# A change to a kernel

A Trainium2 kernel in raw Bass. Each change is traced through the code before it is run; then its result is given, and at the end why.

## The inputs

From the reference program:

~~~python
kernel_name = 'mk_prb_d1_jaxref_r8_6e9a6e'
~~~

The reference program's inputs, by name, type and shape:

~~~text
L0_attn_x: float32 [16, 256, 256]
L0_attn_wq: float32 [256, 256]
L0_attn_wk: float32 [256, 256]
L0_attn_wv: float32 [256, 256]
L0_attn_wo: float32 [256, 256]
L0_attn_fq1_w: float32 [16, 16]
L0_attn_fq1_b: float32 [16]
L0_attn_fq2_w: float32 [16, 16]
L0_attn_fq2_b: float32 [16]
L0_attn_fk1_w: float32 [16, 16]
L0_attn_fk1_b: float32 [16]
L0_attn_fk2_w: float32 [16, 16]
L0_attn_fk2_b: float32 [16]
L0_attn_norm_w: float32 [16]
L0_ffn_router_w: float32 [8, 256]
L0_ffn_gate_w: float32 [8, 512, 256]
L0_ffn_up_w: float32 [8, 512, 256]
L0_ffn_down_w: float32 [8, 256, 512]
~~~

## The kernel

This version passes the check below. Parts that the changes do not touch are left out, as marked.

~~~python
from contextlib import ExitStack
import concourse.bass as bass
from concourse import mybir
from concourse.alu_op_type import AluOpType as ALU
F32 = mybir.dt.float32
F32R = mybir.dt.float32r
BF16 = mybir.dt.bfloat16
I32 = mybir.dt.int32
U32 = mybir.dt.uint32
ACT = mybir.ActivationFunctionType
X_AXIS = mybir.AxisListType.X
P = 128
NT = 4096
D = 256
KC = D // P
BLK = 512
NBLK = NT // BLK
TT = BLK // P
DK = 16
HH = P // DK
PAIRS = HH // 2
NE = 8
NI = 512
IC = NI // P
TOP_P = 0.9
LN_EPS = 1e-5
RMS_EPS = 1e-5
AUG = D + NE
# ... lines 29 to 34 stand in the diff
NGROUP = 2 * 2 * PAIRS
NS = 2
LAG = 2
DMA = 16
def group(i):
    return i // (2 * PAIRS), i // PAIRS % 2, i % PAIRS
class Chain:
    def __init__(self, eng, sem, base=None):
        self.eng, self.sem, self.base, self.n = eng, sem, base, 0
    def link(self, ins):
        ins.then_inc(self.sem, 1)
        self.n += 1
        self.eng.wait_ge(self.sem, self.n if self.base is None else self.base + self.n)
class TileCounts:
    def __init__(self, eng, n_tiles):
        self.eng, self.n_tiles = eng, n_tiles
        self.present = eng.alloc_register("tiles_of_expert")
        self.following = eng.alloc_register("tiles_of_next")
# ... lines 53 to 62 stand in the diff
    ctx = ExitStack()
    with ctx:
        def sb(name, shape, dt=F32):
            return ctx.enter_context(nc.sbuf_tensor(name, shape, dt))
        def ps(name, shape, dt=F32):
            return ctx.enter_context(nc.psum_tensor(name, shape, dt))
        def sem(name):
# ... lines 70 to 72 left out
        table = nc.dram_tensor("gather_table", [NT, AUG], F32, kind="Internal").ap()
# ... lines 74 to 78 left out
        before = sb("before", [P, P], BF16)
        ones_bf = sb("ones_bf", [P, P], BF16)
        lo_iota = sb("lo_iota", [P, P])
        hi_iota = sb("hi_iota", [P, NT // P])
# ... lines 83 to 89 left out
        wqk_hi = sb("wqk_hi", [P, 4, KC, D], F32R)
        wqk_lo = sb("wqk_lo", [P, 4, KC, D], F32R)
        wvr_hi = sb("wvr_hi", [P, KC, AUG], F32R)
        wvr_lo = sb("wvr_lo", [P, KC, AUG], F32R)
        wo_hi = sb("wo_hi", [P, KC, D], F32R)
        wo_lo = sb("wo_lo", [P, KC, D], F32R)
        feat = sb("feat", [P, 4, P])
        w_raw = sb("w_raw", [P, WE])
        w_hi = [sb(f"w_hi{i}", [P, WE], F32R) for i in range(2)]
        w_lo = [sb(f"w_lo{i}", [P, WE], F32R) for i in range(2)]
# ... lines 100 to 102 left out
        idx_acc = sb("idx_acc", [P, NE, 2, NT // P])
        idx_all = sb("idx_all", [P, NE * (NT // P)], U32)
        n_tiles = sb("n_tiles", [1, NE + 1], I32)
# ... lines 106 to 108 left out
        xa = sb1("xa", [P, TT, D])
# ... lines 110 to 118 left out
        xna = sb1("xna", [P, TT, AUG])
# ... lines 120 to 132 left out
        on = sb1("on", [P, 2, BLK])
        on_hi = sb1("on_hi", [P, 2, BLK], F32R)
        on_lo = sb1("on_lo", [P, 2, BLK], F32R)
        xr = sb1("xr", [P, TT, D])
        yout = sb1("yout", [P, TT, D])
# ... lines 138 to 152 left out
        oh_hi = sb1("oh_hi", [P, TT * NE, NT // P])
        oh_rhs = sb1("oh_rhs", [P, TT * NE, 2, NT // P], BF16)
# ... lines 155 to 158 left out
        idx_f = sb2("idx_f", [P, NE, NT // P])
        cnt_i = sb2("cnt_i", [1, NE], I32)
        xg = sb2("xg", [P, SUB, AUG])
        g_idx = sb2("g_idx", [P, SUB], U32)
        s_idx = sb2("s_idx", [P, SUB], U32)
        gT_hi = sb2("gT_hi", [P, KC, FT], F32R)
        gT_lo = sb2("gT_lo", [P, KC, FT], F32R)
        sg = sb2("sg", [P, IC, FT])
        h = sb2("h", [P, IC, FT])
        h_hi = sb2("h_hi", [P, IC, FT], F32R)
        h_lo = sb2("h_lo", [P, IC, FT], F32R)
        ybuf = sb2("ybuf", [P, SUB, D])
        w_tok = sb2("w_tok", [P, (NE * MAX_TILES + 1) * SUB * NE])
        A = [ps(f"A{i}", [P, 512]) for i in range(4)]
        S = [ps(f"S{i}", [P, 512]) for i in range(2)]
# ... lines 174 to 179 left out
        ms_bank = A[1]
        xt_banks = [A[2], A[0]]
        scores_banks = S
        O = [ps(f"O{i}", [P, 512]) for i in range(2)]
        names = ("small_in vo_in natural masks counts feat_ok fused_ps fused_ok split_ok setup_dve setup_act "
                 "x_in xn_ok xt_ps xhi_ok xlo_ok lg_ok proj_ps t2_ok qk_ok v_ps v_ok kf_ok kt_ps kt_ok kv_ps kv_ok "
                 "s_ps s_ok pv_ps sq_ok ms_ps ro_ok var_ok rs0_ok ln_x_ok ln_o_ok on_ok onhi_ok onlo_ok wo_ps xr_in yout_free y_ok "
# ... lines 187 to 193 stand in the diff
         s_ps, s_ok, pv_ps, sq_ok, ms_ps, ro_ok, var_ok, rs0_ok, ln_x_ok, ln_o_ok, on_ok, onhi_ok, onlo_ok, wo_ps, xr_in, yout_free, y_ok,
# ... lines 195 to 201 stand in the diff
        down0 = 2 * KC * NI
        def bank_gu(ic):
            return (A[1], A[2], A[3], S[0])[ic]
        block = ctx.enter_context(nc.Block())
        @block.sync
        def _(sp):
            sp.dma_start(xa[:, :, :], x_blk[0]).then_inc(x_in, DMA)
            sp.dma_start(smalls[:, :], small).then_inc(small_in, DMA)
            sp.dma_start(nat, wqk_nat).then_inc(natural, DMA)
            sp.dma_start(wvr_raw, wvr).then_inc(vo_in, DMA)
            sp.dma_start(wo_raw, wo).then_inc(vo_in, DMA)
            sp.wait_ge(split_ok, 2)
            sp.dma_start(w_raw[:, :], wffn[0]).then_inc(w_in, DMA)
            sp.wait_ge(xn_ok, 1)
            sp.dma_start(xa[:, :, :], x_blk[1]).then_inc(x_in, DMA)
            def first_half(s, first, more):
                if not first:
                    sp.wait_ge(y_ok, 2 * s)
                    sp.dma_start(xr[:, :, :], x_blk[s - 1]).then_inc(xr_in, DMA)
                sp.wait_ge(w_ok, s + 1)
                sp.dma_start(table_blk[s], xna[:, :, :]).then_inc(table_in, DMA)
                if not first:
                    sp.wait_ge(y_ok, 2 * s + 2)
                    sp.dma_start(out_blk[s - 1], yout[:, :, :]).then_inc(yout_free, DMA)
                if more:
                    sp.wait_ge(xn_ok, s + 2)
# ... lines 228 to 234 stand in the diff
            first_half(NBLK - 2, False, False)
            first_half(NBLK - 1, False, False)
            sp.wait_ge(y_ok, 2 * NBLK)
            sp.dma_start(xr[:, :, :], x_blk[NBLK - 1]).then_inc(xr_in, DMA)
# ... lines 239 to 245 stand in the diff
            g = nc.gpsimd
            g.memset(ident[:, :], 0.0).then_inc(pool_step, 1)
            g.memset(head_mask[:, :, :], 1.0).then_inc(pool_step, 1)
            g.memset(causal[:, :], 1.0).then_inc(pool_step, 1)
            g.memset(before[:, :], 1.0).then_inc(pool_step, 1)
            g.memset(lower_e[:, :, :], 1.0).then_inc(pool_step, 1)
            pool.wait_ge(pool_step, 5)
# ... lines 253 to 266 left out
            g.tensor_scalar(head_mean[:, :], head_mask[:, :, :].rearrange("p h d -> p (h d)"), 1.0 / DK, None,
                            ALU.mult).then_inc(masks, 1)
# ... lines 269 to 271 left out
            g.iota(hi_iota[:, :], pattern=[[P, NT // P]], base=0, channel_multiplier=0,
                   allow_small_or_imprecise_dtypes=True)
            g.iota(part[:, :], pattern=[[0, 1]], base=0, channel_multiplier=1, allow_small_or_imprecise_dtypes=True)
            g.iota(from_end[:, :], pattern=[[-P, TT]], base=NT - 1, channel_multiplier=-1,
# ... lines 276 to 281 left out
            g.memset(yout[:, 0, 0:1], 0.0).then_inc(yout_free, DMA)
            def first_keys(s, half):
# ... lines 284 to 286 left out
                g.tensor_tensor(kf[:, half, :, :], first[0], first[1], ALU.add).then_inc(kf_ok, 1)
            def outputs_low(s, half):
                pool.wait_ge(onhi_ok, 2 * s + half + 1)
                g.tensor_tensor(on_lo[:, half, :], on[:, half, :], on_hi[:, half, :].bitcast(F32),
                                ALU.subtract).then_inc(onlo_ok, 1)
            def low_piece(par, c0):
                whi = w_hi[par][:, bass.ds(c0, PW)]
# ... lines 294 to 303 stand in the diff
                    pool.wait_ge(yout_free, 2 * DMA)
                    g.iota(s_idx[:, :], pattern=[[P, SUB]], base=0, channel_multiplier=1).then_inc(pool_step, 1)
# ... lines 306 to 312 stand in the diff
                    outputs_low(s - 1, 1)
                first_keys(s, 1)
                if last:
                    for piece in range(PIECES):
                        pool.wait_ge(whi_ok, piece + 1)
                        low_piece(0, piece * PW)
# ... lines 319 to 325 left out
            with pool.Fori(0, NBLK - 2) as s:
# ... lines 327 to 334 left out
            step = pool.alloc_register("pool_steps")
            pool.reg_mov(step, 13)
            def link(ins):
                ins.then_inc(pool_step, 1)
                pool.wait_ge(pool_step, pool.snap(step) + 1)
                pool.reg_add(step, step, 1)
                pool.sem_inc(pool_gate, 1)
            pool.wait_ge(tab_ok, 1)
            pool.wait_ge(table_in, DMA * NBLK)
# ... lines 344 to 351 stand in the diff
                n = pool.snap(done)
                pool.wait_ge(xg_free, n + 1)
                pool.wait_ge(wt_ok, n + 1)
                pool.sem_inc(pool_gate, 1)
                link(g.tensor_copy(g_idx[:, :], idx_all[:, bass.ds(col, SUB)]))
                for sub in range(SUB):
                    pool.indirect_dma_start(
# ... lines 359 to 415 stand in the diff
            a.preload_act_table_set("natural_log_exp_and_others")
            def token_rstd(s):
                act.wait_ge(var_ok, s + 1)
                a.activation(ln_x[:, :], var_eps[:, :], ACT.Ln).then_inc(ln_x_ok, 1)
                act.wait_ge(ln_x_ok, s + 1)
                a.activation(rstd_x[:, :], ln_x[:, :], ACT.Exp, scale=-0.5).then_inc(rs0_ok, 1)
            def head_rstd(s, half):
# ... lines 423 to 425 left out
                a.activation(rstd_o[:, half, :], ln_o[:, half, :], ACT.Exp, scale=-0.5).then_inc(ro_ok, 1)
            def heads_hi(s, half):
                act.wait_ge(on_ok, 2 * s + half + 1)
                a.activation(on_hi[:, half, :], on[:, half, :], ACT.Copy).then_inc(onhi_ok, 1)
            def front(s, banks=xt_banks):
                for c in range(KC):
                    act.wait_ge(xt_ps, KC * s + c + 1)
                    a.activation(xT_hi[:, c, :], banks[c][:, :], ACT.Copy).then_inc(xhi_ok, 1)
            def one_hot_tokens(s):
                act.wait_ge(slot_ok, s + 1)
                a.activation(oh_rhs[:, :, 0, :], oh_hi[:, :, :], ACT.Copy, scale=part[:, 0:1])
                for t in range(TT):
                    e = slice(t * NE, (t + 1) * NE)
                    last = a.activation(oh_rhs[:, e, 1, :], oh_hi[:, e, :], ACT.Copy, scale=tile_no[:, t:t + 1])
                last.then_inc(oh_ok, 1)
            def keys2(s, half):
                act.wait_ge(proj_ps, 4 * s + (1, 4)[half])
                for par in range(2):
                    a.activation(t2k[:, half, par, :], k_banks[half][1][:, :], ACT.Identity, bias=parity_b[:, par:par + 1],
                                 scale=parity[:, par:par + 1]).then_inc(t2_ok, 1)
            def queries2(s, half):
                act.wait_ge(proj_ps, 4 * s + half + 2)
                a.activation(t2q[:, half, :], q_banks[half][1][:, :], ACT.Identity, bias=bq2[:, 0:1],
                             scale=DK ** -0.5).then_inc(t2_ok, 1)
            def high_piece(par, c0):
                a.activation(w_hi[par][:, bass.ds(c0, PW)], w_raw[:, bass.ds(c0, PW)], ACT.Copy).then_inc(whi_ok, 1)
            def values_out(s, t):
                act.wait_ge(v_ps, TT * s + (1, 3, 2, 4)[t])
                a.activation(vz[:, t, :, 0:4:3, :], values_banks[t][:, 0:D].rearrange("p (g e d) -> p g e d", e=2, d=DK),
                             ACT.Copy).then_inc(v_ok, 1)
            def keys_by_token(s, half):
                act.wait_ge(kt_ps, 2 * s + half + 1)
                a.activation(k_tok[:, half, :, :].rearrange("p b m -> p (b m)"), kt_banks[half][:, 0:2 * P],
                             ACT.Copy).then_inc(kt_ok, 1)
            def squares(s, half):
                act.wait_ge(pv_ps, NGROUP * s + NGROUP // 2 * (half + 1))
                a.activation(sq[:, half, :], O[half][:, :], ACT.Square).then_inc(sq_ok, 1)
            def first_half(s, first, last):
# ... lines 464 to 481 left out
                if last:
                    act.wait_ge(w_in, DMA)
                    for piece in range(PIECES):
                        high_piece(0, piece * PW)
# ... lines 486 to 496 left out
            for f in range(4):
# ... lines 498 to 500 left out
                a.activation(wqk_hi[:, f, :, :].rearrange("p c n -> p (c n)"), A[f][:, :], ACT.Copy).then_inc(setup_act, 1)
# ... lines 502 to 506 left out
            with act.Fori(0, NBLK - 2) as s:
                second_half(s, False)
                first_half(s + 1, False, False)
            second_half(NBLK - 2, False)
            first_half(NBLK - 1, False, True)
            second_half(NBLK - 1, True)
            squares(NBLK - 1, 1)
            head_rstd(NBLK - 1, 1)
            heads_hi(NBLK - 1, 1)
            one_hot_tokens(NBLK - 1)
# ... lines 517 to 569 stand in the diff
            chain_reg = dve.alloc_register("dve_base")
            dve.reg_mov(chain_reg, 0)
            def norm_stats(s, chain):
                dve.wait_ge(x_in, DMA * s + DMA)
                for t in range(TT):
                    last = v.bn_stats(stats[:, t, :], xa[:, t, :])
                chain.link(last)
                dve.sem_inc(dve_gate, 1)
                for t in range(TT):
                    last = v.bn_aggr(mv[:, t, :], stats[:, t, :])
                chain.link(last)
                v.tensor_scalar(var_eps[:, :], mv[:, :, 1], LN_EPS, None, ALU.add).then_inc(var_ok, 1)
            def norm_refine(s, chain):
                dve.wait_ge(rs0_ok, s + 1)
                chain.link(v.tensor_tensor(newton[:, :], rstd_x[:, :], rstd_x[:, :], ALU.mult))
                chain.link(v.tensor_tensor(newton[:, :], newton[:, :], var_eps[:, :], ALU.mult))
                chain.link(v.tensor_scalar(newton[:, :], newton[:, :], -0.5, 1.5, ALU.mult, ALU.add))
                chain.link(v.tensor_tensor(rstd_x[:, :], rstd_x[:, :], newton[:, :], ALU.mult))
            def norm_apply(s, first=False):
                if not first:
                    dve.wait_ge(table_in, DMA * s)
                    dve.wait_ge(xt_ps, KC * s)
                for t in range(TT):
                    last = v.tensor_scalar(xna[:, t, 0:D], xa[:, t, :], mv[:, t, 0:1], rstd_x[:, t:t + 1],
                                           ALU.subtract, ALU.mult)
                last.then_inc(xn_ok, 1)
            def tokens_low(s, c, banks=xt_banks):
                dve.wait_ge(xhi_ok, KC * s + c + 1)
                v.tensor_tensor(xT_lo[:, c, :], banks[c][:, :], xT_hi[:, c, :].bitcast(F32), ALU.subtract).then_inc(xlo_ok, 1)
            def logits_out(s, half):
                dve.wait_ge(v_ok, TT * s + 2 * half + 2)
                v.tensor_copy(lg[:, half, :], values_banks[half][:, D:AUG])
                v.tensor_copy(lg[:, half + 2, :], values_banks[half + 2][:, D:AUG]).then_inc(lg_ok, 1)
            def queries(s, half):
                dve.wait_ge(t2_ok, 6 * s + half + 3)
                v.scalar_tensor_tensor(q[:, half, :], q_banks[half][0][:, :], smalls[:, 4 * DK:4 * DK + 1], t2q[:, half, :],
                                       ALU.add, ALU.mult).then_inc(qk_ok, 1)
            def keys(s, half):
                for par in range(2):
                    dve.wait_ge(t2_ok, 6 * s + (1, 5)[half] + par)
                    v.scalar_tensor_tensor(kz[:, half, par, :], k_banks[half][0][:, :], smalls[:, 4 * DK + 2:4 * DK + 3],
                                           t2k[:, half, par, :], ALU.add, ALU.mult).then_inc(qk_ok, 1)
            def masked_scores(s, i):
                dve.wait_ge(s_ps, NGROUP * s + i + 1)
                v.tensor_tensor(s_sb[:, i % NS, :, :], scores_banks[i % NS][:, :].rearrange("p (n c) -> p n c", n=4),
                                causal[:, :].unsqueeze(1).to_broadcast([P, 4, P]), ALU.mult).then_inc(s_ok, 1)
            def softmax_head(s, chain):
                dve.wait_ge(lg_ok, 2 * s + 2)
                chain.link(v.tensor_reduce(mx[:, :], lg[:, :, :], axis=X_AXIS, op=ALU.max))
                v.tensor_tensor(ls[:, :, :], lg[:, :, :], mx[:, :].unsqueeze(2).to_broadcast([P, TT, NE]),
                                ALU.subtract).then_inc(ls_ok, 1)
            def softmax_tail(s, chain):
                dve.wait_ge(ex_ok, s + 1)
                chain.link(v.tensor_reduce(sm[:, :], ex[:, :, :], axis=X_AXIS, op=ALU.add))
                chain.link(v.reciprocal(sm[:, :], sm[:, :]))
                chain.link(v.tensor_tensor(pr[:, :, :], ex[:, :, :], sm[:, :].unsqueeze(2).to_broadcast([P, TT, NE]),
                                           ALU.mult))
            def choose(s, step, chain):
                pf = pr[:, :, :].unsqueeze(2).to_broadcast([P, TT, NE, NE])
                pe = pr[:, :, :].unsqueeze(3).to_broadcast([P, TT, NE, NE])
                if step == 0:
                    v.tensor_tensor(c_gt[:, :, :, :], pf, pe, ALU.is_gt)
                    chain.link(v.tensor_tensor(c_eq[:, :, :, :], pf, pe, ALU.is_equal))
                if step == 1:
                    chain.link(v.tensor_tensor(c_eq[:, :, :, :], c_eq[:, :, :, :],
                                               lower_e[:, :, :].unsqueeze(1).to_broadcast([P, TT, NE, NE]), ALU.mult))
                    chain.link(v.tensor_tensor(c_gt[:, :, :, :], c_gt[:, :, :, :], c_eq[:, :, :, :], ALU.add))
                if step == 2:
                    chain.link(v.tensor_tensor(c_gt[:, :, :, :], c_gt[:, :, :, :], pf, ALU.mult))
                    chain.link(v.tensor_reduce(cum[:, :, :], c_gt[:, :, :, :], axis=X_AXIS, op=ALU.add))
                    chain.link(v.tensor_scalar(keep[:, :, :], cum[:, :, :], TOP_P, None, ALU.is_le))
                    v.tensor_copy(sel[:, :, :], keep[:, :, :]).then_inc(sel_ok, 1)
                    v.tensor_tensor(xna[:, :, D:AUG], pr[:, :, :], keep[:, :, :], ALU.mult).then_inc(w_ok, 1)
            def slots(s, step, chain):
                if step == 0:
                    dve.wait_ge(rank_ps, s + 1)
                    for t in range(TT):
                        chain.link(v.tensor_tensor(base[:, t + 1, :], base[:, t, :],
                                                   rank_bank[:, TT * NE + t * NE:TT * NE + (t + 1) * NE], ALU.add))
                    v.tensor_tensor(slot[:, :, :], rank_bank[:, 0:TT * NE].rearrange("p (t e) -> p t e", t=TT),
                                    base[:, 0:TT, :], ALU.add).then_inc(rank_ok, 1)
                    return
                chain.link(v.tensor_scalar(keep[:, :, :], keep[:, :, :], -1.0, 1.0, ALU.mult, ALU.add))
                chain.link(v.tensor_tensor(keep[:, :, :], keep[:, :, :],
                                           from_end[:, :].unsqueeze(2).to_broadcast([P, TT, NE]), ALU.mult))
                dve.wait_ge(rank_ok, s + 1)
                chain.link(v.tensor_tensor(slot[:, :, :], slot[:, :, :], keep[:, :, :], ALU.add))
                chain.link(v.tensor_copy(slot_i[:, :, :], slot[:, :, :]))
                chain.link(v.tensor_scalar(lo_i[:, :, :], slot_i[:, :, :], P - 1, None, ALU.bitwise_and))
                chain.link(v.tensor_copy(slot_lo[:, :, :], lo_i[:, :, :]))
                chain.link(v.tensor_tensor(slot_hi[:, :, :], slot[:, :, :], slot_lo[:, :, :], ALU.subtract))
                n = TT * NE
                hi = slot_hi[:, :, :].rearrange("p t e -> p (t e)")
                v.tensor_tensor(oh_hi[:, :, :], hi_iota[:, :].unsqueeze(1).to_broadcast([P, n, NT // P]),
                                hi.unsqueeze(2).to_broadcast([P, n, NT // P]), ALU.is_equal).then_inc(slot_ok, 1)
                v.tensor_scalar(from_end[:, :], from_end[:, :], float(-BLK), None, ALU.add)
                chain.link(v.tensor_copy(base[:, 0, :], base[:, TT, :]))
            def one_hot(s, t):
                ins = v.tensor_tensor(oh_lo[:, t * NE:(t + 1) * NE, :], lo_iota[:, :].unsqueeze(1).to_broadcast([P, NE, P]),
# ... lines 669 to 671 left out
            def head_norm(s, half, chain):
                dve.wait_ge(ro_ok, 2 * s + half + 1)
                v.tensor_tensor(on[:, half, :], O[half][:, :], rstd_o[:, half, :], ALU.mult).then_inc(on_ok, 1)
            def state(s, half):
                dve.wait_ge(kv_ps, 2 * s + half + 1)
                v.tensor_tensor(kv[:, half, :, :], kt_banks[half][:, 2 * P:4 * P].rearrange("p (n m) -> p n m", n=2),
                                head_mask[:, :, :].rearrange("p h d -> p (h d)").unsqueeze(1).to_broadcast([P, 2, P]),
                                ALU.mult).then_inc(kv_ok, 1)
            def add_residual(s, i):
                if i == 0:
                    dve.wait_ge(xr_in, DMA * s + DMA)
                    dve.wait_ge(yout_free, DMA * s + DMA)
                dve.wait_ge(wo_ps, 2 * s + i + 1)
                v.tensor_tensor(yout[:, 2 * i:2 * i + 2, :], wo_banks[i][:, :].rearrange("p (t d) -> p t d", t=2),
                                xr[:, 2 * i:2 * i + 2, :], ALU.add).then_inc(y_ok, 1)
            def add_indices(s):
                dve.wait_ge(idx_ps, s + 1)
                v.tensor_tensor(idx_acc[:, :, :, :].rearrange("p e a n -> p (e a n)"),
                                idx_bank[:, :], idx_acc[:, :, :, :].rearrange("p e a n -> p (e a n)"),
                                ALU.add).then_inc(idx_ok, 1)
                v.tensor_scalar(tile_no[:, :], tile_no[:, :], float(TT), None, ALU.add)
# ... lines 693 to 756 left out
            dve.wait_ge(small_in, DMA)
            dve.wait_ge(masks, 1)
            for f in range(4):
                v.tensor_tensor(feat[:, f, :].rearrange("p (h d) -> p h d", h=HH), head_mask[:, :, :],
                                smalls[:, f * DK:(f + 1) * DK].unsqueeze(1).to_broadcast([P, HH, DK]),
                                ALU.mult).then_inc(feat_ok, 1)
            norm_refine(0, chain)
            norm_apply(0, True)
            for par in range(2):
                last = v.tensor_reduce(parity[:, par:par + 1], head_mask[:, par:HH:2, 0:1].rearrange("p h d -> p d h"),
                                       axis=X_AXIS, op=ALU.add)
            chain.link(last)
            v.tensor_scalar(parity_b[:, :], parity[:, :], smalls[:, 4 * DK + 3:4 * DK + 4], None, ALU.mult)
            v.tensor_scalar(bq2[:, :], smalls[:, 4 * DK + 1:4 * DK + 2], DK ** -0.5, None,
                            ALU.mult).then_inc(setup_dve, 1)
            for c in range(KC):
                tokens_low(0, c, S)
            for f in range(4):
                dve.wait_ge(setup_act, f + 1)
                v.tensor_tensor(wqk_lo[:, f, :, :].rearrange("p c n -> p (c n)"), A[f][:, :],
                                wqk_hi[:, f, :, :].rearrange("p c n -> p (c n)").bitcast(F32),
                                ALU.subtract).then_inc(fused_ok, 1)
            dve.wait_ge(vo_in, 2 * DMA)
            for c in range(KC):
                last = v.tensor_scalar(wo_raw[:, c, :], wo_raw[:, c, :], smalls[:, 4 * DK + 4:4 * DK + 5], None,
                                       ALU.mult)
            chain.link(last)
            v.tensor_copy(wvr_hi[:, :, :], wvr_raw)
            chain.link(v.tensor_copy(wo_hi[:, :, :], wo_raw))
            v.tensor_tensor(wvr_lo[:, :, :], wvr_raw, wvr_hi[:, :, :].bitcast(F32), ALU.subtract)
            v.tensor_tensor(wo_lo[:, :, :], wo_raw, wo_hi[:, :, :].bitcast(F32), ALU.subtract).then_inc(split_ok, 1)
# ... lines 788 to 793 left out
            dve.reg_mov(chain_reg, chain.n)
            with dve.Fori(0, NBLK - 2) as s:
                chain = Chain(dve, dve_step, dve.snap(chain_reg))
                second_half(s, False, chain)
                first_half(s + 1, False, False, chain)
                dve.reg_add(chain_reg, chain_reg, chain.n)
            chain = Chain(dve, dve_step, dve.snap(chain_reg))
# ... lines 801 to 804 left out
            one_hot(NBLK - 1, 3)
            add_indices(NBLK - 1)
            dve.wait_ge(idx_ok, NBLK + 1)
            dve.wait_ge(table_in, DMA * NBLK)
            chain.link(v.scalar_tensor_tensor(idx_f[:, :, :], idx_acc[:, :, 1, :], float(P), idx_acc[:, :, 0, :],
                                              ALU.mult, ALU.add))
            v.tensor_copy(idx_all[:, :], idx_f[:, :, :].rearrange("p e n -> p (e n)"))
# ... lines 812 to 856 stand in the diff
            def product(out_ap, l_hi, l_lo, r_hi, r_lo, n, k):
                mm(out_ap, l_hi, r_hi, start=(k == 0), stop=False)
                mm(out_ap, l_hi, r_lo, start=False, stop=False)
                return mm(out_ap, l_lo, r_hi, start=False, stop=(k == n - 1))
            def transposes(s, c, banks=xt_banks):
                pe.wait_ge(xn_ok, s + 1)
# ... lines 863 to 870 left out
            def values_logits(s, t):
                tok = slice(t * P, (t + 1) * P)
                for c in range(KC):
                    o = product(values_banks[t][:, 0:AUG], xT_hi[:, c, tok], xT_lo[:, c, tok],
# ... lines 875 to 887 left out
            def values(s, i, first=False):
# ... lines 889 to 895 left out
                if chunk == 1 and g == 0:
                    pe.wait_ge(kv_ok, 2 * s + half + 1)
                    for b in range(2):
                        second = slice((2 * b + 1) * P, (2 * b + 2) * P)
                        mm(O[half][:, second], kv[:, half, b, :], q[:, half, second], start=False, stop=True,
                           skip_group_check=True)
                pe.wait_ge(s_ok, NGROUP * s + i + 1)
                for n in range(4):
                    t, par = n // 2 * 2 + chunk, n % 2
                    w = vz[:, t, half * PAIRS + g, 2 * par:2 * par + 2, :].rearrange("p a d -> p (a d)")
                    last = mm(O[half][32 * g:32 * g + 32, t * P:(t + 1) * P], w, s_sb[:, i % NS, n, :],
# ... lines 907 to 920 left out
            def output_projection(s, i):
                pe.wait_ge(onlo_ok, 2 * s + 2)
                for t in (2 * i, 2 * i + 1):
                    tok = slice(t * P, (t + 1) * P)
                    for half in range(2):
                        o = product(wo_banks[i][:, t % 2 * D:(t % 2 + 1) * D], on_hi[:, half, tok], on_lo[:, half, tok],
# ... lines 927 to 1014 left out
            pe.wait_ge(natural, DMA)
            for f in range(4):
                pe.wait_ge(feat_ok, f + 1)
                for kc in range(KC):
                    for hc in range(2):
                        last = mm(A[f][:, kc * D + hc * P:kc * D + hc * P + P], nat[:, f // 2, hc, kc * P:(kc + 1) * P],
# ... lines 1021 to 1026 left out
            pe.nop().then_inc(split_ok, 1)
# ... lines 1028 to 1033 left out
            with pe.Fori(0, NBLK - 2) as s:
# ... lines 1035 to 1037 left out
            first_half(NBLK - 1, False)
            second_half(NBLK - 1, True)
            pe.wait_ge(ln_o_ok, 2 * NBLK - 1)
            mean_squares(NBLK - 1, 1)
            output_projection(NBLK - 1, 0)
            pe.wait_ge(idx_ok, NBLK)
            slot_tokens(NBLK - 1)
# ... lines 1045 to 1050 stand in the diff
            def tokens(n):
                pe.wait_ge(gathered, n * (SUB * DMA) + SUB * DMA)
                for c in range(KC):
                    for sub in range(SUB):
                        last = nc.tensor.transpose(A[0][:, c * FT + sub * P:c * FT + (sub + 1) * P],
                                                   xg[:, sub, c * P:(c + 1) * P], ident[:, :])
                last.then_inc(xg_free, 1)
            tokens(0)
            pe.wait_ge(y_ok, 2 * NBLK + 2)
            tiles = TileCounts(pe, n_tiles)
            with pe.Fori(0, NE // 2) as ep:
                for par in range(2):
                    n = tiles.now()
                    tiles.load_next(ep * 2 + (par + 1))
                    pe.wait_ge(wsplit, ep * (2 * PIECES) + PIECES * (par + 1))
                    pe.sem_inc(pe_gate, 1)
                    with pe.Fori(0, n):
                        t = pe.snap(done)
                        pe.wait_ge(glo_ok, t + 1)
                        for ic in range(IC):
                            pe.wait_ge(h_free, t * IC + (ic + 1))
                            for m in range(2):
                                for c in range(KC):
                                    w = slice(m * KC * NI + c * NI + ic * P, m * KC * NI + c * NI + (ic + 1) * P)
                                    last = product(bank_gu(ic)[:, m * FT:(m + 1) * FT], w_hi[par][:, w], w_lo[par][:, w],
# ... lines 1076 to 1083 stand in the diff
                            for sub in range(SUB):
                                tok = slice(sub * P, (sub + 1) * P)
                                last = product(O[sub][:, 0:D], h_hi[:, ic, tok], h_lo[:, ic, tok],
                                               w_hi[par][:, w], w_lo[par][:, w], IC, ic)
                                if ic == IC - 1:
                                    last.then_inc(y_ps, 1)
                        pe.reg_add(done, done, 1)
                    tiles.step()
def kernel(**inputs):
# ... lines 1093 to 1098 left out
    arrays = {
        "x": a["x"].reshape(NT, D),
# ... lines 1101 to 1105 left out
        "wffn": np.concatenate([
# ... lines 1107 to 1113 left out
    out = nc.dram_tensor("out", [NT, D], F32, kind="ExternalOutput").ap()
# ... lines 1115 to 1117 left out
~~~

## The check

Each version is built for the chip and then run in the instruction-level simulator with its race detector on. The run must end, and the outputs must be finite and agree with the reference within bounds. A version can fail by a data race, a semaphore race, a deadlock, NaN or inf, wrong values, a read of memory that it has not written, or a refusal by the build. The simulator fills memory that was never written with NaN and refuses most reads of bytes that still belong to an earlier tile.

## Change 1, to the kernel above

~~~diff
--- before.py
+++ after.py
@@ -29,6 +29,7 @@
 FT = 256
 SUB = FT // P
 MAX_TILES = NT // FT
+MIN_TILES = 2
 WE = KC * NI * 2 + IC * D
 PIECES = 4
 PW = WE // PIECES
@@ -53,10 +54,10 @@
         self.load_next(0)
         self.step()
     def load_next(self, e):
-        n = self.eng.value_load(self.n_tiles[0:1, bass.ds(e, 1)], min_val=1, max_val=MAX_TILES)
+        n = self.eng.value_load(self.n_tiles[0:1, bass.ds(e, 1)], min_val=MIN_TILES, max_val=MAX_TILES)
         self.eng.reg_mov(self.following, n)
     def now(self):
-        return self.eng.snap(self.present, min_val=1, max_val=MAX_TILES)
+        return self.eng.snap(self.present, min_val=MIN_TILES, max_val=MAX_TILES)
     def step(self):
         self.eng.reg_mov(self.present, self.following)
 def build(nc, x, wqk_nat, small, wvr, wo, wffn, out):
@@ -187,7 +188,7 @@
                  "ls_ok ex_ok sel_ok rank_ps rank_ok slot_ok lo_ok oh_ok idx_ps idx_ok w_ok table_in "
                  "dve_step pool_step tab_ok w_in wsplit "
                  "gathered xg_free ghi_ok glo_ok gu_ps silu_ok h_free hhi_ok hlo_ok y_ps ya_ok yd_ok "
-                 "wt_ok scattered pool_gate dve_gate pe_gate act_gate whi_ok")
+                 "wt_ok scattered_a scattered_b pool_gate dve_gate pe_gate act_gate whi_ok")
         sems = {n: sem(n) for n in names.split()}
         (small_in, vo_in, natural, masks, counts, feat_ok, fused_ps, fused_ok, split_ok, setup_dve, setup_act,
          x_in, xn_ok, xt_ps, xhi_ok, xlo_ok, lg_ok, proj_ps, t2_ok, qk_ok, v_ps, v_ok, kf_ok, kt_ps, kt_ok, kv_ps, kv_ok,
@@ -195,7 +196,7 @@
          ls_ok, ex_ok, sel_ok, rank_ps, rank_ok, slot_ok, lo_ok, oh_ok, idx_ps, idx_ok, w_ok, table_in,
          dve_step, pool_step, tab_ok, w_in, wsplit,
          gathered, xg_free, ghi_ok, glo_ok, gu_ps, silu_ok, h_free, hhi_ok, hlo_ok, y_ps, ya_ok, yd_ok,
-         wt_ok, scattered, pool_gate, dve_gate, pe_gate, act_gate, whi_ok) = [sems[n] for n in names.split()]
+         wt_ok, scattered_a, scattered_b, pool_gate, dve_gate, pe_gate, act_gate, whi_ok) = [sems[n] for n in names.split()]
         nat = w_raw[:, 0:2 * KC * D].rearrange("p (m c k) -> p m c k", m=2, c=KC)
         wvr_raw = w_raw[:, 2 * KC * D:2 * KC * D + KC * AUG].rearrange("p (c k) -> p c k", c=KC)
         wo_raw = w_raw[:, 2 * KC * D + KC * AUG:3 * KC * D + KC * AUG].rearrange("p (c k) -> p c k", c=KC)
@@ -228,7 +229,7 @@
                     sp.dma_start(xa[:, :, :], x_blk[s + 2]).then_inc(x_in, DMA)
             def next_weights(e):
                 sp.wait_ge(wsplit, PIECES * e)
-                sp.dma_start(w_raw[:, :], wffn[e]).then_inc(w_in, DMA)
+                sp.dma_start(w_raw[:, :], wffn[min(e, NE - 1)]).then_inc(w_in, DMA)
             first_half(0, True, True)
             with sp.Fori(0, NBLK - 3) as s:
                 first_half(s + 1, False, True)
@@ -239,7 +240,7 @@
             next_weights(1)
             sp.wait_ge(y_ok, 2 * NBLK + 2)
             sp.dma_start(out_blk[NBLK - 1], yout[:, :, :]).then_inc(yout_free, DMA)
-            for e in range(2, NE):
+            for e in range(2, NE + 1):
                 next_weights(e)
         @block.gpsimd
         def _(pool):
@@ -294,10 +295,10 @@
                 g.tensor_tensor(w_lo[par][:, bass.ds(c0, PW)], w_raw[:, bass.ds(c0, PW)], whi.bitcast(F32),
                                 ALU.subtract).then_inc(wsplit, 1)
             def add_rows():
-                for sub in range(SUB):
+                for sub, landed in enumerate((scattered_a, scattered_b)):
                     pool.indirect_dma_start(
                         out=out, out_offset=bass.IndirectOffsetOnAxis(ap=s_idx[:, sub:sub + 1], axis=0),
-                        in_=ybuf[:, sub, :], in_offset=None, compute_op=ALU.add).then_inc(scattered, DMA)
+                        in_=ybuf[:, sub, :], in_offset=None, compute_op=ALU.add).then_inc(landed, DMA)
             def add_zeros(n):
                 if n == 0:
                     pool.wait_ge(xn_ok, NBLK)
@@ -306,7 +307,8 @@
                     g.memset(ybuf[:, :, :], 0.0).then_inc(pool_step, 1)
                     pool.wait_ge(pool_step, 13)
                 else:
-                    pool.wait_ge(scattered, n * (SUB * DMA))
+                    pool.wait_ge(scattered_a, n * DMA)
+                    pool.wait_ge(scattered_b, n * DMA)
                 add_rows()
             def first_half(s, first, last):
                 if not first:
@@ -344,8 +346,6 @@
             done = pool.alloc_register("tiles_done")
             col1 = pool.alloc_register("col1")
             col2 = pool.alloc_register("col2")
-            pieces = pool.alloc_register("pieces")
-            piece_col = pool.alloc_register("piece_col")
             for r in (done, col1, col2):
                 pool.reg_mov(r, 0)
             def gather(col):
@@ -359,57 +359,35 @@
                         out=xg[:, sub, :], out_offset=None, in_=table,
                         in_offset=bass.IndirectOffsetOnAxis(ap=g_idx[:, sub:sub + 1], axis=0)).then_inc(gathered, DMA)
             def scatter():
-                pool.wait_ge(yout_free, DMA * (NBLK + 1))
+                link(g.tensor_copy(s_idx[:, :], idx_all[:, bass.ds(pool.snap(col2, min_val=0, max_val=NE * (NT // P) - SUB), SUB)]))
                 n = pool.snap(done)
-                pool.wait_ge(ya_ok, n + 1)
-                pool.wait_ge(yd_ok, n + 1)
-                pool.wait_ge(scattered, (n + 1) * (SUB * DMA))
+                pool.wait_ge(ya_ok, n)
+                pool.wait_ge(yd_ok, n)
                 pool.sem_inc(pool_gate, 1)
-                link(g.tensor_copy(s_idx[:, :], idx_all[:, bass.ds(pool.snap(col2, min_val=0, max_val=NE * (NT // P) - SUB), SUB)]))
                 add_rows()
+            pool.wait_ge(yout_free, DMA * (NBLK + 1))
             tiles = TileCounts(pool, n_tiles)
-            with pool.Fori(0, NE // 2) as ep:
-                for par in range(2):
-                    pool.reg_mov(pieces, PIECES)
-                    if par == 1:
-                        with pool.If(ep > NE // 2 - 2):
-                            pool.reg_mov(pieces, 0)
-                        pool.sem_inc(pool_gate, 1)
-                    n = tiles.now()
-                    tiles.load_next(ep * 2 + (par + 1))
-                    with pool.Fori(0, n) as j:
-                        col = pool.snap(ep * (2 * NT // P) + (par * (NT // P)) + j * SUB)
-                        gather(col)
-                        with pool.If(pool.snap(done) > LAG - 1):
-                            scatter()
-                        pool.sem_inc(pool_gate, 1)
-                        pool.reg_add(done, done, 1)
-                        pool.reg_mov(col2, col1)
-                        pool.reg_mov(col1, col)
-                        with pool.If(j > 0):
-                            with pool.If(j < pool.snap(pieces) + 1):
-                                pool.wait_ge(whi_ok, ep * (2 * PIECES) + PIECES * (par + 1) + j)
-                                pool.sem_inc(pool_gate, 1)
-                                pool.reg_mov(piece_col, j * PW - PW)
-                                low_piece(1 - par, pool.snap(piece_col, min_val=0, max_val=(PIECES - 1) * PW))
-                            pool.sem_inc(pool_gate, 1)
-                        pool.sem_inc(pool_gate, 1)
-                    with pool.If(n < PIECES + 1):
-                        for piece in range(PIECES):
-                            with pool.If(n + PIECES - pool.snap(pieces) < piece + 2):
-                                pool.wait_ge(whi_ok, ep * (2 * PIECES) + (PIECES * (par + 1) + 1 + piece))
-                                pool.sem_inc(pool_gate, 1)
-                                low_piece(1 - par, piece * PW)
-                            pool.sem_inc(pool_gate, 1)
+            with pool.Fori(0, NE) as e:
+                n = tiles.now()
+                tiles.load_next(e + 1)
+                with pool.Fori(0, n) as j:
+                    col = pool.snap(e * (NT // P) + j * SUB)
+                    gather(col)
+                    with pool.If(pool.snap(done) > LAG - 1):
+                        scatter()
                     pool.sem_inc(pool_gate, 1)
-                    tiles.step()
+                    pool.reg_add(done, done, 1)
+                    pool.reg_mov(col2, col1)
+                    pool.reg_mov(col1, col)
+                tiles.step()
             gather(0)
             scatter()
             pool.reg_add(done, done, 1)
             pool.reg_mov(col2, col1)
             scatter()
             pool.reg_add(done, done, 1)
-            pool.wait_ge(scattered, (pool.snap(done) + 1) * (SUB * DMA))
+            pool.wait_ge(scattered_a, (pool.snap(done) + 1) * DMA)
+            pool.wait_ge(scattered_b, (pool.snap(done) + 1) * DMA)
         @block.scalar
         def _(act):
             a = nc.scalar
@@ -517,53 +495,47 @@
             a.preload_act_table_set("silu_and_others")
             done = act.alloc_register("act_tiles")
             act.reg_mov(done, 0)
-            pieces = act.alloc_register("act_pieces")
-            piece_col = act.alloc_register("act_piece_col")
+            wcol = act.alloc_register("act_weight_col")
+            act.reg_mov(wcol, 0)
             def tokens_hi(n):
                 act.wait_ge(xg_free, n + 2)
                 a.activation(gT_hi[:, :, :].rearrange("p c t -> p (c t)"), A[0][:, :], ACT.Copy).then_inc(ghi_ok, 1)
+                a.activation(w_tok[:, bass.ds(n * (SUB * NE), SUB * NE)].rearrange("p (a e) -> p a e", a=SUB),
+                             xg[:, :, D:AUG], ACT.Copy).then_inc(wt_ok, 1)
+            def outputs_a(t):
+                act.wait_ge(y_ps, t * SUB + 1)
+                act.wait_ge(scattered_a, (t + 2) * DMA)
+                c = act.snap(wcol, min_val=0, max_val=NE * MAX_TILES * SUB * NE)
+                a.activation(ybuf[:, 0, :], O[0][:, 0:D], ACT.Copy, scale=w_tok[:, bass.ds(c, 1)]).then_inc(ya_ok, 1)
+            def tile(e):
+                t = act.snap(done, min_val=0, max_val=NE * MAX_TILES - 1)
+                for ic in range(IC):
+                    act.wait_ge(gu_ps, t * IC + (ic + 1))
+                    a.activation(sg[:, ic, :], bank_gu(ic)[:, 0:FT], ACT.Silu).then_inc(silu_ok, 1)
+                    act.wait_ge(h_free, t * IC + (ic + 1 + IC))
+                    a.activation(h_hi[:, ic, :], h[:, ic, :], ACT.Copy).then_inc(hhi_ok, 1)
+                    if ic == 1:
+                        outputs_a(t)
+                tokens_hi(t + 1)
+                act.reg_mov(wcol, t * (SUB * NE) + e)
+                act.reg_add(done, done, 1)
             tokens_hi(0)
             tiles = TileCounts(act, n_tiles)
             with act.Fori(0, NE // 2) as ep:
                 for par in range(2):
-                    act.reg_mov(pieces, PIECES)
-                    if par == 1:
-                        with act.If(ep > NE // 2 - 2):
-                            act.reg_mov(pieces, 0)
-                        act.sem_inc(act_gate, 1)
                     n = tiles.now()
                     tiles.load_next(ep * 2 + (par + 1))
-                    def next_weights():
-                        act.wait_ge(yd_ok, act.snap(done) + 2)
-                        act.wait_ge(w_in, (ep * 2 + (par + 2)) * DMA)
-                        act.sem_inc(act_gate, 1)
-                    with act.Fori(0, n) as j:
-                        with act.If(j < act.snap(pieces)):
-                            next_weights()
-                            act.reg_mov(piece_col, j * PW)
-                            high_piece(1 - par, act.snap(piece_col, min_val=0, max_val=(PIECES - 1) * PW))
-                            with act.If(n < PIECES):
-                                with act.If(n - j < 2):
-                                    for piece in range(1, PIECES):
-                                        with act.If(n < piece + 1):
-                                            high_piece(1 - par, piece * PW)
-                                        act.sem_inc(act_gate, 1)
-                                act.sem_inc(act_gate, 1)
-                            act.sem_inc(act_gate, 1)
-                        act.sem_inc(act_gate, 1)
-                        t = act.snap(done, min_val=0, max_val=NE * MAX_TILES - 1)
-                        for ic in range(IC):
-                            act.wait_ge(gu_ps, t * IC + (ic + 1))
-                            a.activation(sg[:, ic, :], bank_gu(ic)[:, 0:FT], ACT.Silu).then_inc(silu_ok, 1)
-                            act.wait_ge(h_free, t * IC + (ic + 1 + IC))
-                            a.activation(h_hi[:, ic, :], h[:, ic, :], ACT.Copy).then_inc(hhi_ok, 1)
-                        tokens_hi(t + 1)
-                        act.wait_ge(y_ps, t * SUB + 1)
-                        act.wait_ge(scattered, (t + 3) * (SUB * DMA))
-                        a.activation(ybuf[:, 0, :], O[0][:, 0:D], ACT.Copy,
-                                     scale=w_tok[:, bass.ds(t * (SUB * NE) + (ep * 2 + par), 1)]).then_inc(ya_ok, 1)
-                        act.reg_add(done, done, 1)
+                    act.wait_ge(w_in, (ep * 2 + (par + 2)) * DMA)
+                    act.sem_inc(act_gate, 1)
+                    for piece in range(PIECES // 2):
+                        high_piece(1 - par, piece * PW)
+                    tile(ep * 2 + par)
+                    for piece in range(PIECES // 2, PIECES):
+                        high_piece(1 - par, piece * PW)
+                    with act.Fori(1, n):
+                        tile(ep * 2 + par)
                     tiles.step()
+            outputs_a(act.snap(done, min_val=0, max_val=NE * MAX_TILES))
         @block.vector
         def _(dve):
             v = nc.vector
@@ -812,45 +784,60 @@
             chain.link(v.tensor_scalar(cum[0:1, 0, :], base[0:1, 0, :], float(FT - 1), None, ALU.add))
             chain.link(v.tensor_copy(cnt_i[:, :], cum[0:1, 0, :]))
             chain.link(v.tensor_scalar(cnt_i[:, :], cnt_i[:, :], FT.bit_length() - 1, None, ALU.arith_shift_right))
-            chain.link(v.memset(n_tiles[:, NE:NE + 1], 1))
-            chain.link(v.tensor_scalar(n_tiles[:, 0:NE], cnt_i[:, :], 1, None, ALU.max))
-            v.memset(h[:, :, 2:3], 0.0).then_inc(ya_ok, 2)
+            chain.link(v.memset(n_tiles[:, NE:NE + 1], MIN_TILES))
+            chain.link(v.tensor_scalar(n_tiles[:, 0:NE], cnt_i[:, :], MIN_TILES, None, ALU.max))
             v.memset(h[:, :, 0:1], 0.0).then_inc(h_free, IC)
-            v.memset(h[:, :, 1:2], 0.0).then_inc(yd_ok, 2)
             v.memset(h[:, :, 3:4], 0.0).then_inc(wt_ok, 1)
             v.memset(h[:, :, 4:5], 0.0).then_inc(tab_ok, 1)
             for i in range(2):
                 add_residual(NBLK - 1, i)
             done = dve.alloc_register("dve_tiles")
             dve.reg_mov(done, 0)
+            wcol = dve.alloc_register("dve_weight_col")
+            dve.reg_mov(wcol, 0)
             def tokens_lo(n):
                 dve.wait_ge(ghi_ok, n + 1)
                 v.tensor_tensor(gT_lo[:, :, :].rearrange("p c t -> p (c t)"), A[0][:, :],
                                 gT_hi[:, :, :].rearrange("p c t -> p (c t)").bitcast(F32), ALU.subtract).then_inc(glo_ok, 1)
-                v.tensor_copy(w_tok[:, bass.ds(n * (SUB * NE), SUB * NE)].rearrange("p (a e) -> p a e", a=SUB),
-                              xg[:, :, D:AUG]).then_inc(wt_ok, 1)
+            def outputs_b(t):
+                dve.wait_ge(y_ps, t * SUB + 2)
+                dve.wait_ge(scattered_b, (t + 2) * DMA)
+                dve.wait_ge(wt_ok, t + 1)
+                c = dve.snap(wcol, min_val=0, max_val=NE * MAX_TILES * SUB * NE - NE)
+                v.tensor_scalar(ybuf[:, 1, :], O[1][:, 0:D], w_tok[:, bass.ds(c + NE, 1)], None, ALU.mult).then_inc(yd_ok, 1)
+            def tile(e):
+                t = dve.snap(done, min_val=0, max_val=NE * MAX_TILES - 1)
+                for ic in range(IC):
+                    dve.wait_ge(silu_ok, t * IC + (ic + 1))
+                    v.tensor_tensor(h[:, ic, :], sg[:, ic, :], bank_gu(ic)[:, FT:2 * FT], ALU.mult).then_inc(h_free, 1)
+                    dve.wait_ge(hhi_ok, t * IC + (ic + 1))
+                    v.tensor_tensor(h_lo[:, ic, :], h[:, ic, :], h_hi[:, ic, :].bitcast(F32),
+                                    ALU.subtract).then_inc(hlo_ok, 1)
+                    if ic == 1:
+                        outputs_b(t)
+                tokens_lo(t + 1)
+                dve.reg_mov(wcol, t * (SUB * NE) + e)
+                dve.reg_add(done, done, 1)
+            def low_piece(par, c0, n):
+                dve.wait_ge(whi_ok, n)
+                whi = w_hi[par][:, bass.ds(c0, PW)]
+                v.tensor_tensor(w_lo[par][:, bass.ds(c0, PW)], w_raw[:, bass.ds(c0, PW)], whi.bitcast(F32),
+                                ALU.subtract).then_inc(wsplit, 1)
             tokens_lo(0)
             tiles = TileCounts(dve, n_tiles)
             with dve.Fori(0, NE // 2) as ep:
                 for par in range(2):
                     n = tiles.now()
                     tiles.load_next(ep * 2 + (par + 1))
-                    with dve.Fori(0, n):
-                        t = dve.snap(done, min_val=0, max_val=NE * MAX_TILES - 1)
-                        for ic in range(IC):
-                            dve.wait_ge(silu_ok, t * IC + (ic + 1))
-                            v.tensor_tensor(h[:, ic, :], sg[:, ic, :], bank_gu(ic)[:, FT:2 * FT], ALU.mult).then_inc(h_free, 1)
-                            dve.wait_ge(hhi_ok, t * IC + (ic + 1))
-                            v.tensor_tensor(h_lo[:, ic, :], h[:, ic, :], h_hi[:, ic, :].bitcast(F32),
-                                            ALU.subtract).then_inc(hlo_ok, 1)
-                        tokens_lo(t + 1)
-                        dve.wait_ge(y_ps, t * SUB + 2)
-                        dve.wait_ge(scattered, (t + 3) * (SUB * DMA))
-                        v.tensor_scalar(ybuf[:, 1, :], O[1][:, 0:D],
-                                        w_tok[:, bass.ds(t * (SUB * NE) + (NE + par) + ep * 2, 1)], None,
-                                        ALU.mult).then_inc(yd_ok, 1)
-                        dve.reg_add(done, done, 1)
+                    for piece in range(PIECES // 2):
+                        low_piece(1 - par, piece * PW, ep * (2 * PIECES) + (PIECES * (par + 1) + 1 + piece))
+                    tile(ep * 2 + par)
+                    for piece in range(PIECES // 2, PIECES):
+                        low_piece(1 - par, piece * PW, ep * (2 * PIECES) + (PIECES * (par + 1) + 1 + piece))
+                    with dve.Fori(1, n):
+                        tile(ep * 2 + par)
                     tiles.step()
+            outputs_b(dve.snap(done, min_val=0, max_val=NE * MAX_TILES))
         @block.tensor
         def _(pe):
             mm = nc.tensor.matmul
@@ -1045,6 +1032,7 @@
             pe.wait_ge(ln_o_ok, 2 * NBLK)
             output_projection(NBLK - 1, 1)
             pe.nop().then_inc(xg_free, 1)
+            pe.nop().then_inc(y_ps, SUB)
             pe.wait_ge(tab_ok, 1)
             done = pe.alloc_register("pe_tiles")
             pe.reg_mov(done, 0)
@@ -1076,8 +1064,8 @@
                                                    gT_hi[:, c, :], gT_lo[:, c, :], KC, c)
                             last.then_inc(gu_ps, 1)
                         tokens(t + 1)
-                        pe.wait_ge(ya_ok, t + 2)
-                        pe.wait_ge(yd_ok, t + 2)
+                        pe.wait_ge(ya_ok, t + 1)
+                        pe.wait_ge(yd_ok, t + 1)
                         for ic in range(IC):
                             pe.wait_ge(hlo_ok, t * IC + (ic + 1))
                             w = slice(down0 + ic * D, down0 + (ic + 1) * D)
~~~

### Trace

1. The diff, hunk by hunk.
   - `MIN_TILES = 2` bounds `load_next`, `now` and `n_tiles`.
   - `scattered` splits into `scattered_a` and `scattered_b`, one per `sub`.
   - SP loads `wffn[min(e, NE - 1)]` for e up to 8.
   - Pool: `add_rows`, `add_zeros` and `scatter` are reworked. The `s_idx` copy moves ahead of the waits, `low_piece` leaves the tile loop, and the loop runs over `NE`.
   - ACT: `w_tok` copy, `outputs_a` one tile late, weight pieces around the first tile.
   - DVE: `outputs_b` one tile late, `low_piece`, initial credits on `ya_ok`/`yd_ok` dropped.
   - PE: a nop adds 2 to `y_ps`; the `ya_ok`/`yd_ok` waits become `t + 1`.

2. Tile counts. `max` with 2 makes n at least 2, so `Fori(1, n)` runs at least once. Slots come from `from_end` for unselected tokens, whose weight is `pr * keep` = 0, so an extra tile adds zeros. `load_next(8)` reads `n_tiles[NE]`, which the memset fills. Closed.

3. Columns of `w_tok`. Its width is (128+1)·16 = 2064. The largest `wcol` is 127·16+7 = 2039, and DVE's `c + NE` is 2047. `tokens_hi(128)` ends at 2064. All in bounds.

4. `y_ps`. The nop gives 2 and each tile 2 more. Tile t-1, sub 0 gives 2+2(t-1)+1 = 2t+1, the wait of `outputs_a(t)`; sub 1 gives 2t+2. At t=0 both pass at once and a dummy result of old `O` data goes to `ybuf`. PE waits `ya_ok >= t + 1` before its down products overwrite `O`. Closed.

5. Does `outputs_b(0)` read `w_tok` column 8 under too small a wait, `wt_ok >= 1`? ACT writes it in `tokens_hi(0)`, making `wt_ok` 2. DVE first waited on `silu_ok >= 1`, posted by a later ACT instruction; the Trainium skill's PSUM page calls the ScalarE queue strict FIFO and says engine-attached updates fire on completion. ACT's own read at `outputs_a(0)` follows `h_free` from DVE, which followed `silu_ok`. For later t, `wt_ok >= t + 1` is exactly `tokens_hi(t-1)`. Closed.

6. Weights. With the old `yd_ok` wait gone, does ACT overwrite `w_hi[1 - par]` under PE? PW is 768, so pieces 0 and 1 cover columns 0–1535, all below `down0` = 2048. Gate/up products of the previous expert's last tile precede `tokens` on PE, and `tokens_hi` waited on that `xg_free`. Pieces 2 and 3 follow `tile`, whose `gu_ps` waits concern products issued after the earlier tile's down products. Closed. DVE `low_piece` waits 5, 6, 7, 8 for expert 0, after the first four `whi_ok`; PE waits 4(e+1) on `wsplit`. SP's e=8 waits 32, met after expert 6; ACT's last wait is 9·16, met by loads 0 to 8. Closed.

7. Deadlock. Scatter at done=n needs `ya_ok >= n`, given in tile n-1. `gather` at done=n needs `xg_free` n+1 and `wt_ok` n+1, both from tile n-2. Tile t's `outputs_a(t)` needs the scatter at done=t. At the end, `outputs_a(N)` needs N+2, which the scatter at done=N supplies, and the last scatter needs `ya_ok` N+1, supplied next. The moved `yout_free` wait needs SP's last store, which depends on DVE and PE work before the gathered tiles. No cycle is visible.

8. How many zero adds precede the tiles? The calls of `add_zeros` are in left-out lines. The passing code ends with `(done + 1)`, where done = N+2 and N tiles scatter, so at least three zero adds exist; three makes the old `(t + 3)` wait exact. For t ≥ 1 the new wait t+2 equals everything issued: 3+(t-1). For t=0 it is 2 of 3.

9. Can `outputs_a(0)` then write `ybuf[:, 0, :]` while the third zero add reads it? Only `scattered_a >= 32` precedes it; the third's increment is not required. `gathered` comes from later Pool DMAs, but the Trainium skill's DMA page states that DMAs are not ordered without a completion semaphore. The printed waits do not order them, though in time the zero add is far earlier. The same holds for `ybuf[:, 1, :]` under DVE. Left-out lines might add a wait; none is printed.

10. `s_idx`. The old `scatter` waited on `scattered` for every earlier scatter, then copied `s_idx`. Now `link(g.tensor_copy(s_idx[:, :], ...` comes first, and `ya_ok >= n` only after it. Is the previous scatter, which takes its row offsets from `s_idx`, complete? Take n=5. Before `scatter`, `gather` waited `wt_ok >= 6`, so `tokens_hi(4)` ran, after `outputs_a(3)`, which waited `scattered_a >= 5·16`. Issued so far are three zero adds and scatters at done 2, 3 and 4, six in all. The sixth, issued at done=4, is not covered.

11. Another path for that sixth? `xg_free >= 6` is `tokens(4)` in PE tile 3, following h of tile 2 and older scatters. `ya_ok >= 5` would cover it, since `outputs_a(4)` waits `6·16`, but that wait stands after the copy. So the copy to `s_idx` and the sixth DMA's use of it are unordered on every trip. The one possible closure is that the Q7 cores read the offsets while generating descriptors, before the next Pool instruction. The Trainium skill says descriptors are generated on Q7 cores, but also that consecutive Pool instructions are no barrier between cores, so that does not order the copy either.

12. `ybuf` and `out` in the steady state: scatter at done=n follows `outputs_a(n-1)` and `outputs_b(n-1)`, which waited on all earlier scatters of their half, and `outputs_a(n)` waits for its own. Closed.

13. Weighing: counts, weights and the end of the run close. Two accesses stay open: the `s_idx` rewrite under the previous scatter, on every trip, and the dummy `ybuf` write under the third zero add. Both would show as unordered accesses. The forecast is a data race on `s_idx`, with doubt about whether the offsets count as read at issue.

Verdict before the run: it fails with a data race (chance of passing: 40 in 100).

### Result

The version failed with a data race.

~~~text
RaceCondition: Single-core race (core 0)
WRITE(s_idx) without proper synchronization with prior op READ(s_idx) that updates scattered_a to 64, but this WRITE only waited on scattered_a >= 48.
Prior Instruction I-346 :  PL DMACopy out=[dt.float32@out_set:[[256, 4096], [1, 256]]] in=[dt.float32@ybuf_set:[[512, 128], [1, 256]], dt.uint32@s_idx_set:[[2, 128], [1, 1]], R[Pool_last_index_344]] queue=qPoolDynamic mode=Copy oob_is_err=True cce_op=AluOpType.add single_packet=False ant_dge_precooked=False  update:S[scattered_a]+=16
Current Instruction I-327 :  PL TensorCopy out=[dt.uint32@s_idx_set:[[2, 128], [1, 2]]] in=[dt.uint32@idx_all_set:R[Pool_tmp_330][[256, 128], [1, 2]]]  update:S[pool_step]++1
~~~

## Trying a fix

Steps 10 and 11 found it: write I-327 on `s_idx` waited for `scattered_a >= 48`, while I-346 raises it to 64. A repair needs all `n + 1` earlier adds of each half complete before the copy; waits there keep the copy ahead of `ya_ok` and `yd_ok`.

~~~diff
--- before.py
+++ after.py
@@ -360,6 +360,9 @@
                         in_offset=bass.IndirectOffsetOnAxis(ap=g_idx[:, sub:sub + 1], axis=0)).then_inc(gathered, DMA)
             def scatter():
+                n = pool.snap(done)
+                pool.wait_ge(scattered_a, (n + 1) * DMA)
+                pool.wait_ge(scattered_b, (n + 1) * DMA)
+                pool.sem_inc(pool_gate, 1)
                 link(g.tensor_copy(s_idx[:, :], idx_all[:, bass.ds(pool.snap(col2, min_val=0, max_val=NE * (NT // P) - SUB), SUB)]))
-                n = pool.snap(done)
                 pool.wait_ge(ya_ok, n)
                 pool.wait_ge(yd_ok, n)
~~~

With the likely three zero adds, `3 + (n - 2) = n + 1` adds of each half stand issued at `done = n`, so both waits cover every reader of `s_idx` and need no future scatter, including the two after the loop. The remaining risk is a later fault that this race hid, in the delayed outputs or the weight pieces. The dummy `ybuf` writes of tile 0 came before the reported copy and raised nothing. Chance of passing: 82 in 100.

The patched version passed the check.

The pass confirms the waits before the copy, with three zero adds still likely, as the forecast says. The patched version was not run on a chip. The patch cures the fault and keeps the copy ahead of the `ya_ok` and `yd_ok` waits, but gives up its overlap with the previous row additions. Placing the copy after those two waits would also order it, through `outputs_a(n - 1)` and `outputs_b(n - 1)`.

## Why change 1 failed

A write over bytes that an earlier DMA reads must be ordered after that read; a wait that covers the semaphore value posted by the DMA's completion gives the order, whether it stands before the write or is carried by another wait. The message reports that no such wait covered 64. Before the change `pool.wait_ge(scattered, (n + 1) * (SUB * DMA))` stood ahead of the copy and gave that order.

On a chip, the Trainium skill's GPSIMD page says consecutive Pool instructions are no barrier between Q7 cores; when the DMA's offsets are read is not settled here, so harm is unclear (not run).

The trace in hindsight. Steps 10 and 11 decided it. Their example at n = 5 recounts as 80 covered against 96 issued, the same gap of one DMA as in the message. With three zero adds, 64 is the add issued at done = 2, so the reported copy is the one at done = 3. The "on every trip" of steps 11 and 13 is too wide: at done = 2 the earlier reader is a zero add, and that visit raised nothing. The result settles the doubt whether offsets count as read at issue: the checker does not count the offsets as read when the DMA is issued. Steps 8 and 9 rested on left-out `add_zeros` calls. Step 9's suspicion, `ybuf` under the third zero add, was not reported, and the patched version keeps those lines and passed. The likely order is through the Pool queue: the gathers follow the zero adds, within one ring a later packet's write comes after an earlier packet's read, and `tokens(0)` waits on `gathered` before `outputs_a(0)` and `outputs_b(0)` can run. That rests on the packets sharing rings, since nothing is ordered across engines. Step 13's "Both would show as unordered accesses" was false for the `ybuf` write.

To carry over. When a copy into an offset buffer is moved ahead of waits, check that the completion of the previous indirect DMA reading that buffer is still waited on before the copy, counting what other waits carry along.
